# A change to a kernel

A Trainium2 kernel in Tile for eight cores. Each change is traced through the code before it is run; then its result is given, and at the end why.

## The inputs

From the reference program:

~~~python
kernel_name = 'mk_recurrent_d1_jaxref_r4_19575c'
_drawn_inputs = setup_float32
def setup_float32(seed: int=0):
    np.random.seed(seed)
    _w = jnp.asarray
    def _L0_attn_setup():
        import jax, jax.numpy as jnp
        import numpy as np
        def soft_clamp(x, lo, hi, sharpness):
            c = (hi + lo) / 2.0
            r = (hi - lo) / 2.0
            xn = (x - c) / (r + 1e-08)
            return jnp.tanh(xn * sharpness) / sharpness * r + c
        key = jax.random.key(0)
        ks = jax.random.split(key, 7)
        B, L, D, N = (2, 512, 256, 16)
        x = jax.random.normal(ks[0], (B, L, D), dtype=jnp.float32)
        Wdt = jax.random.normal(ks[1], (D, D), dtype=jnp.float32) * 0.02
        bdt = jnp.full((D,), -2.0, dtype=jnp.float32)
        WB = jax.random.normal(ks[2], (N, D), dtype=jnp.float32) * (1.0 / np.sqrt(D))
        WC = jax.random.normal(ks[3], (N, D), dtype=jnp.float32) * (1.0 / np.sqrt(D))
        A_log = jax.random.normal(ks[4], (D, N), dtype=jnp.float32) * 0.1
        Dp = jnp.full((D,), 0.1, dtype=jnp.float32)
        return {'x': x, 'Wdt': Wdt, 'bdt': bdt, 'WB': WB, 'WC': WC, 'A_log': A_log, 'Dp': Dp}
    _L0_attn_in = _L0_attn_setup()
    def _L0_ffn_setup():
        import jax, jax.numpy as jnp
        import numpy as np
        import math
        N_EXP = 8
        TOP_K = 2
        CAPACITY_FACTOR = 1.25
        def _capacity(num_tokens):
            cap = math.floor(TOP_K * CAPACITY_FACTOR * num_tokens / N_EXP)
            cap += cap % 2
            return int(cap)
        key = jax.random.key(0)
        k1, k2, k3, k4 = jax.random.split(key, 4)
        B, C, d = (4, 256, 256)
        x = jax.random.normal(k1, (B, C, d), dtype=jnp.float32)
        w_g = jax.random.normal(k2, (d, N_EXP), dtype=jnp.float32) * 0.02
        c_fc = jax.random.normal(k3, (N_EXP, d, 4 * d), dtype=jnp.float32) * 0.02
        c_proj = jax.random.normal(k4, (N_EXP, 4 * d, d), dtype=jnp.float32) * 0.02
        return {'x': x, 'w_g': w_g, 'c_fc': c_fc, 'c_proj': c_proj}
    _L0_ffn_in = _L0_ffn_setup()
    _d = {'L0_attn_x': _L0_attn_in['x'], 'L0_attn_Wdt': _L0_attn_in['Wdt'], 'L0_attn_bdt': _L0_attn_in['bdt'], 'L0_attn_WB': _L0_attn_in['WB'], 'L0_attn_WC': _L0_attn_in['WC'], 'L0_attn_A_log': _L0_attn_in['A_log'], 'L0_attn_Dp': _L0_attn_in['Dp'], 'L0_ffn_w_g': _L0_ffn_in['w_g'], 'L0_ffn_c_fc': _L0_ffn_in['c_fc'], 'L0_ffn_c_proj': _L0_ffn_in['c_proj']}
    _x0 = _d['L0_attn_x']
    _d['L0_attn_x'] = jax.random.normal(jax.random.fold_in(jax.random.key(0), 1), (4, 1024, 256), dtype=_x0.dtype)
    del _x0
    return _d
def setup_float32(seed=0):
    import zlib
    import numpy as np
    out = dict(_drawn_inputs(seed))
    spreads = {'L0_attn_bdt': (-2.0, 0.6), 'L0_attn_Dp': (0.10000000149011612, 0.6)}
    factors = {'L0_attn_Wdt': 8.0, 'L0_attn_A_log': 8.0}
    for name, (base, spread) in spreads.items():
        noise = np.random.default_rng([zlib.crc32(name.encode()), seed]).standard_normal(out[name].shape)
        drawn = base * np.exp(spread * noise) if base else spread * noise
        out[name] = jnp.asarray(drawn.astype(out[name].dtype))
    for name, factor in factors.items():
        out[name] = (out[name] * factor).astype(out[name].dtype)
    return out
def setup_inputs():
    return {k: jnp.asarray(v).astype(jnp.bfloat16) for k, v in setup_float32(0).items()}
~~~

## The kernel

This version passes the check below. Parts that the changes do not touch are left out, as marked.

~~~python
import numpy as np
import ml_dtypes
from concourse import bass, mybir
from concourse.libnrt import (
    PhysicalAddress,
    get_dma_mask_from_physical,
    logical_to_physical_core_id,
)
from concourse.kernels.custom_comms.operand import DstId, remote_transfer
F32 = mybir.dt.float32
BF16 = mybir.dt.bfloat16
U32 = mybir.dt.uint32
Act = mybir.ActivationFunctionType
Op = mybir.AluOpType
AX = mybir.AxisListType
def input_shard_spec():
    return {
        "L0_ffn_c_fc": (("core_a", "core_b", "hbm"), None, None),
        "L0_ffn_c_proj": (("core_a", "core_b", "hbm"), None, None),
    }
def _consts():
    f = np.zeros((128, 138), np.float32)
# ... lines 23 to 41 left out
def kernel(tc, ins, outs):
    nc = tc.nc
    V, S, G, PE = nc.vector, nc.scalar, nc.gpsimd, nc.tensor
    x = ins["L0_attn_x"]
    Wdt, bdt = ins["L0_attn_Wdt"], ins["L0_attn_bdt"]
    WB, WC = ins["L0_attn_WB"], ins["L0_attn_WC"]
# ... lines 48 to 54 left out
    obuf = nc.dram_tensor("obuf", (8, 128, 1280), BF16)
    c_scr = nc.dram_tensor("c_scr", (16, 1024), BF16)
# ... lines 57 to 60 left out
    with ExitStack() as es:
        P = es.enter_context(tc.sbuf_pool(name="main", bufs=1))
        R2 = es.enter_context(tc.sbuf_pool(name="rot", bufs=2))
        PS = es.enter_context(tc.psum_pool(name="ps", bufs=1))
        def ps(shape, tag, bufs=1, dt=F32):
            return PS.tile(shape, dt, name=tag, tag=tag, bufs=bufs)
        rq = [P.tile([128, 4], F32, name=f"rq{i}") for i in range(2)]
        sq_ = [P.tile([128, 4], F32, name=f"sq{i}") for i in range(2)]
        cnt_all = P.tile([128, 8, 16], F32, name="cnt_all")
        tbr = P.tile([128, 8, 20], F32, name="tbr")
# ... lines 71 to 100 left out
        def spread_wait(sem, n, dst):
            cc.wait_inc(sem, n, acquire=[dst])
# ... lines 103 to 152 left out
        SU = tc.sbuf_pool(name="setup", bufs=1)
        su = SU.__enter__()
        xs = su.tile([128, 8, 256], BF16, name="xs")
# ... lines 156 to 160 left out
        cbs = P.tile([128, 592], BF16, name="cbs")
        S.dma_start(out=cbs[:], in_=cb_d[:, :])
        wdn = su.tile([128, 2, 256], BF16, name="wdn")
        S.dma_start(out=wdn[:], in_=Wdt[:, :].rearrange("(o p) i -> p o i", p=128))
        wbc = su.tile([32, 256], BF16, name="wbc")
        S.dma_start(out=wbc[0:16, :], in_=WB[:, :])
        S.dma_start(out=wbc[16:32, :], in_=WC[:, :])
        cfs = P.tile([128, 138], F32, name="cfs")
        S.dma_start(out=cfs[:], in_=cf_d[:, :])
        wgs = su.tile([128, 2, 8], BF16, name="wgs")
        S.dma_start(out=wgs[:], in_=w_g[:, :].rearrange("(k p) e -> p k e", p=128))
        bdc = su.tile([128, 2], BF16, name="bdc")
        nc.sync.dma_start(out=bdc[:], in_=bdt[:].rearrange("(k d) -> d k", k=2))
        als = su.tile([128, 2, 16], BF16, name="als")
        nc.sync.dma_start(out=als[:, 0, :], in_=A_log[bass.ds(hb * 128, 128), :])
        nc.sync.dma_start(out=als[:, 1, :], in_=A_log[0:128, :])
        tab = P.tile([128, 22], F32, name="tab")
        nc.sync.dma_start(out=tab[:], in_=ct_d[bass.ds(pid * 128, 128), :])
        dps = su.tile([1, 128], BF16, name="dps")
        nc.sync.dma_start(out=dps[:], in_=Dp[bass.ds(hb * 128, 128)].rearrange("(a d) -> a d", a=1))
        fcw = P.tile([128, 2, 1024], BF16, name="fcw")
        nc.sync.dma_start(out=fcw[:], in_=c_fc[0].rearrange("(k p) f -> p k f", p=128))
        cpw = P.tile([128, 8, 256], BF16, name="cpw")
        nc.sync.dma_start(out=cpw[:], in_=c_proj[0].rearrange("(f p) d -> p f d", p=128))
        xo = P.tile([128, 8, 128], BF16, name="xo")
# ... lines 186 to 191 left out
        cst = P.tile([128, 12], F32, name="cst")
# ... lines 193 to 196 left out
        nhalf = P.tile([128, 10], F32, name="nhalf")
        V.memset(nhalf[:], -0.5)
        half = cst[:, 2:10]
        tiny = P.tile([128, 4], F32, name="tiny")
        V.memset(tiny[:], 1e-30)
        zrow = P.tile([8, 128], F32, name="zrow")
        V.memset(zrow[:], 0.0)
        SPL, TNH = Act.Softplus, Act.Tanh
        dum = P.tile([128, 1], F32, name="dum")
        S.activation(out=dum[:], in_=cst[:, 2:3], func=SPL)
        def bc(ap, shape):
            return ap.rearrange("p (j a) -> p j a", a=1).to_broadcast(shape)
        WT = su.tile([128, 2, 288], BF16, name="WT")
        xT = su.tile([128, 2, 1024], BF16, name="xT")
        bst = su.tile([128, 8, 6], F32, name="bst")
        mv = su.tile([128, 8, 2], F32, name="mv")
        rstd = su.tile([128, 8], F32, name="rstd")
        vpe = su.tile([128, 8], F32, name="vpe")
        nmr = su.tile([128, 8], F32, name="nmr")
        xn = su.tile([128, 8, 256], BF16, name="xn")
        xnT = su.tile([128, 2, 1024], BF16, name="xnT")
        bdf = su.tile([128, 2], F32, name="bdf")
# ... lines 219 to 247 left out
        S.copy(out=WT[:, :, 0:256], in_=pw[:])
        S.copy(out=WT[:, :, 256:288], in_=pw2[:])
        S.copy(out=bdf[:], in_=bdc[:])
# ... lines 251 to 287 left out
        idf = su.tile([128, 2, 8], F32, name="idf")
        ixu = P.tile([128, 16], U32, name="ixu")
        tku = P.tile([128, 10], U32, name="tku")
        tk = P.tile([128, 20], F32, name="tk")
        xe = P.tile([128, 10, 256], BF16, name="xe", tag="xeo", bufs=1)
        xeT = P.tile([128, 2, 1280], BF16, name="xeT")
        pk = P.tile([128, 2, 8], F32, name="pk")
        oh = su.tile([128, 2, 8, 8], BF16, name="oh")
        cnt = su.tile([128, 16], F32, name="cnt")
        rk = su.tile([128, 2, 8, 8], F32, name="rk")
        swg = su.tile([128, 8], F32, name="swg")
        lg = su.tile([128, 8, 8], F32, name="lg")
        tmp8 = su.tile([128, 8, 8], F32, name="tmp8")
        v8 = su.tile([128, 8, 8], F32, name="v8")
        i8 = su.tile([128, 8, 8], U32, name="i8")
        dlt = su.tile([128, 8], F32, name="dlt")
        tot = su.tile([128, 2, 8, 8], F32, name="tot")
        V.tensor_copy(out=swg[:], in_=pg)
# ... lines 306 to 309 left out
        V.tensor_tensor(out=lg[:], in0=pl, in1=tmp8[:], op=Op.subtract)
        V.tensor_tensor(out=lg[:], in0=lg[:], in1=bc(rstd[:], [128, 8, 8]), op=Op.mult)
# ... lines 312 to 315 left out
        V.tensor_tensor(out=dlt[:], in0=v8[:, :, 1], in1=v8[:, :, 0], op=Op.subtract)
        V.tensor_copy(out=idf[:], in_=i8[:, :, 0:2].rearrange("p j k -> p k j"))
# ... lines 318 to 322 left out
        thA = P.tile([128, 2, 1024], F32, name="thA")
        scr = su.tile([128, 4096], BF16, name="scr")
        dtO = su.tile([128, 1024], F32, name="dtO")
# ... lines 326 to 347 left out
        Bs = su.tile([128, 8, 16], F32, name="Bs")
        Bb = su.tile([128, 8, 16], BF16, name="Bb")
        Cb = su.tile([128, 8, 16], BF16, name="Cb")
        V.tensor_scalar(out=Bs[:], in0=pbc[:, :, 0:16], scalar1=0.099, scalar2=None, op0=Op.mult)
        V.tensor_copy(out=Bb[:], in_=Bs[:])
        V.tensor_copy(out=Cb[:], in_=pbc[:, :, 16:32])
        Ub = su.tile([128, 8], F32, name="Ub")
        bsq = su.tile([128, 8, 16], F32, name="bsq")
        V.tensor_tensor(out=bsq[:], in0=Bs[:], in1=Bs[:], op=Op.mult)
        V.tensor_reduce(out=Ub[:], in_=bsq[:], axis=AX.X, op=Op.add)
# ... lines 358 to 362 left out
        V.tensor_copy(out=tot[:], in_=ptot[:])
# ... lines 364 to 367 left out
        diag = [P.tile([128, 4, 16, 128], BF16, name=f"diag{H}") for H in range(2)]
        def mkdiag(j):
            G.affine_select(
                out=diag[j // 4][:, j % 4], in_=Bb[:, j, :].rearrange("p (n a) -> p n a", a=1).to_broadcast([128, 16, 128]),
                pattern=[[0, 16], [-1, 128]], compare_op=Op.is_equal, fill=0.0, base=0, channel_multiplier=1,
            )
# ... lines 374 to 377 left out
        V.tensor_copy(out=rk[:].rearrange("p k j e -> p (k j e)"), in_=prk[:])
        As = P.tile([128, 2, 16], F32, name="As")
        A2s = su.tile([128, 2], F32, name="A2s")
        alf = su.tile([128, 2, 16], F32, name="alf")
        a2 = P.tile([128, 1024], F32, name="a2")
        wp = P.tile([128, 2], F32, name="wp")
        kA = -0.5 / (8.0 + 1e-8)
        S.activation(out=alf[:], in_=als[:], func=TNH, scale=0.5 / (5.0 + 1e-8))
        S.activation(out=alf[:], in_=alf[:], func=Act.Exp, scale=10.0)
# ... lines 387 to 394 left out
        nm = su.tile([128, 16], F32, name="nm")
        V.tensor_reduce(out=nm[:], in_=I32.rearrange("p (q n) -> p n q", n=16), axis=AX.X, op=Op.add)
        V.tensor_tensor(out=nm[:], in0=nm[:], in1=alf[:, 1, :], op=Op.mult)
        V.tensor_reduce(out=A2s[:, 0:1], in_=nm[:], axis=AX.X, op=Op.add)
        V.tensor_scalar(out=A2s[:, 1:2], in0=A2s[:, 0:1], scalar1=kA * 0.0505, scalar2=None, op0=Op.mult)
        V.tensor_scalar(out=A2s[:, 0:1], in0=A2s[:, 0:1], scalar1=kA * 0.099, scalar2=None, op0=Op.mult)
        V.tensor_scalar(out=As[:, 0, :], in0=alf[:, 0, :], scalar1=kA * 0.099, scalar2=None, op0=Op.mult)
        V.tensor_scalar(out=As[:, 1, :], in0=alf[:, 0, :], scalar1=kA * 0.0505, scalar2=None, op0=Op.mult)
        S.activation(out=a2[:], in_=thA[:, 0, :], func=TNH, scale=A2s[:, 0:1], bias=A2s[:, 1:2])
        S.activation(out=a2[:], in_=a2[:], func=Act.Exp, scale=32.0)
# ... lines 405 to 407 left out
        S.activation(out=dlt[:], in_=dlt[:], func=Act.Exp)
        w = su.tile([128, 2, 1024], BF16, name="w")
        wsq = xs[:].rearrange("p j d -> p (j d)").rearrange("p (k t) -> p k t", k=2)
        wo = xT[:, 0, :]
        U = P.tile([128, 8], F32, name="U")
        wT = P.tile([128, 8, 128], BF16, name="wT")
# ... lines 414 to 426 left out
        G.tensor_copy(out=wo, in_=w[:, bass.ds(hbg, 1), :])
        a20 = P.tile([128, 8], F32, name="a20")
        G.tensor_copy(out=a20[:], in_=a2[:].rearrange("p (j t) -> p j t", j=8)[:, :, 0])
        for j in range(2, 6):
            mkdiag(j)
        V.tensor_tensor(out=U[:], in0=pU[:], in1=Ub[:], op=Op.mult)
        pz = ps([128, 1], "m")
        PE.matmul(out=pz[:], lhsT=one32.to_broadcast([128, 128]), rhs=wp[:, 0:1], start=True, stop=True)
        tiles = {}
        def T_(nm_, shape, dt=F32):
            if nm_ not in tiles:
                tiles[nm_] = P.tile(shape, dt, name="t_" + nm_)
            return tiles[nm_]
        ge = [P.tile([128, 1], F32, name=f"ge{i}") for i in range(3)]
        def g_surr(js, X, tag, gi, res, slow=False):
            J = len(js)
            n = J * 128
            c0 = js[0] * 128
            g = T_("g", [128, 1024])[:, 0:n]
            if X is None:
                ub = U[:, js[0] : js[0] + J]
                a2f = a2[:, c0 : c0 + n]
            else:
# ... lines 450 to 459 left out
                a2f = a2[:, c0 : c0 + n]
            pb = [ps([128, 512], tag, bufs=2 if tag in ("u", "ffh") else 1) for _ in range(J // 4)]
            for j in range(J):
                if slow and j == 2:
                    yield
                PE.matmul(
# ... lines 466 to 475 left out
            if J == 4 and js[0] == 0:
                G.tensor_copy(out=ge[gi][:], in_=g[:, 511:512])
            pm = ps([128, 8], "m")
            for j in range(J):
                PE.matmul(
                    out=pm[:, j : j + 1], lhsT=g[:, j * 128 : (j + 1) * 128], rhs=wp[:, 0:1],
                    start=(j == 0), stop=(j == J - 1), skip_group_check=True,
                )
            yield
            m2 = P.tile([128, 8], F32, name="m2", tag="m2", bufs=3)
            if X is None:
                V.tensor_scalar(out=m2[:, 0:J], in0=pm[:, 0:J], scalar1=1e-30, scalar2=None, op0=Op.max)
            else:
# ... lines 489 to 491 left out
        def g_newton(js, n2, isr, nm_, res):
            J = len(js)
            if isr is not None:
                bb = T_("bb", [8, 128])[0:J]
                S.activation(out=bb[:], in_=isr[:], func=Act.Copy, bias=-1.0)
            pk_ = P.tile([128, 3, 8], F32, name="nk", tag="nk", bufs=2)
# ... lines 498 to 503 left out
            V.tensor_scalar(out=rho, in0=rho, scalar1=1.0, scalar2=0.0, op0=Op.add, op1=Op.max)
            V.tensor_scalar(out=rho, in0=rho, scalar1=0.98, scalar2=None, op0=Op.min)
            yield
            V.tensor_scalar(out=isq, in0=isq, scalar1=0.05, scalar2=0.05e-8, op0=Op.mult, op1=Op.add)
            V.reciprocal(out=sq, in_=isq)
            if isr is None:
                V.tensor_scalar(out=sq, in0=sq, scalar1=-1.0, scalar2=None, op0=Op.add)
            pr = ps([8, 3, 128], "m")
            for q in range(3):
                PE.matmul(
# ... lines 514 to 516 left out
            yield
            if isr is None:
                rsrc = T_("kap", [8, 128])[0:J]
                d = T_("d", [8, 128])[0:J]
                V.tensor_copy(out=rsrc, in_=pr[0:J, 1, :])
                V.tensor_tensor_scan(out=d[:], data0=rsrc, data1=pr[0:J, 2, :], initial=0.0, op0=Op.mult, op1=Op.min)
            else:
                PH["heavy"] = True
# ... lines 525 to 528 left out
                V.scalar_tensor_tensor(out=c[:], in0=c[:], scalar=-1.0, in1=kap[:], op0=Op.add, op1=Op.subtract)
                V.tensor_tensor_scan(out=d[:], data0=Rr[:], data1=c[:], initial=0.0, op0=Op.mult, op1=Op.min)
                V.tensor_tensor(out=d[:], in0=d[:], in1=kap[:], op=Op.add)
                rsrc = pr[0:J, 1, :]
            first = "tmp" not in tiles
            tmp = T_("tmp", [8, 128])
            if first:
# ... lines 536 to 538 left out
            isn = P.tile([J, 128], F32, name="isn_" + nm_, tag="isn" + str(J), bufs=1 if J == 8 else 2)
            IS = P.tile([J, 129], F32, name="IS_" + nm_)
# ... lines 541 to 547 left out
        def g_factors(js, IS, nm_, last, res):
            J = len(js)
# ... lines 550 to 555 left out
            K = 3 if last else 2
# ... lines 557 to 562 left out
            f = P.tile([128, K, J], F32, name="f_" + nm_)
            r = P.tile([128, K, J], F32, name="r_" + nm_)
            V.tensor_copy(out=f[:].rearrange("p a j -> p (a j)"), in_=pr[:, 0 : K * J])
            V.reciprocal(out=r[:], in_=f[:])
            X = dict(isx=f[:, 0, :], sx=r[:, 0, :], se=r[:, 1, :])
            if last:
                X["s"] = r[:, 2, :]
            else:
                f2 = P.tile([128, 2, J], F32, name="f2_" + nm_)
                r2 = P.tile([128, 2, J], F32, name="r2_" + nm_)
# ... lines 573 to 576 left out
        def part(X, lo, n):
            return {k: v[:, lo : lo + n] for k, v in X.items()}
        a = [
            [P.tile([128, 4, 512], F32, name=f"a{H}{q}", tag="a0t" if H == 0 else f"a1{q}", bufs=4 if H == 0 else 1) for q in range(4)]
            for H in range(2)
        ]
        a0 = P.tile([128, 2, 16, 4], F32, name="a0")
        hend = P.tile([128, 16], F32, name="hend")
        wTs = [[P.tile([128, 4, 128], BF16, name=f"wTs{p}{H}") for H in range(2)] for p in range(2)]
        def scale_w(p, H, X):
            for j in range(4):
                if p == 1:
                    S.activation(out=wTs[p][H][:, j, :], in_=wT[:, H * 4 + j, :], func=Act.Copy, scale=X["isx"][:, j : j + 1])
                    continue
                V.tensor_scalar(
                    out=wTs[p][H][:, j, :], in0=wT[:, H * 4 + j, :], scalar1=X["isx"][:, j : j + 1], scalar2=None,
                    op0=Op.mult,
                )
        def rebase(H, q, X, Xprev, eng=None):
            av = a[H][q][:].rearrange("p n (j t) -> p n j t", j=4)
            s0 = a0[:, H, q * 4 : q * 4 + 4, :]
            if eng is S:
                for j in range(1 - H, 4):
                    S.activation(
                        out=av[:, :, j, 0], in_=s0[:, :, j], func=Act.Copy,
                        scale=X["se"][:, j - 1 : j] if j else Xprev["se"][:, 3:4],
                    )
                return
            G.tensor_tensor(
                out=av[:, :, 1:4, 0], in0=s0[:, :, 1:4],
                in1=X["se"][:, 0:3].rearrange("p (b j) -> p b j", b=1).to_broadcast([128, 4, 3]), op=Op.mult,
            )
            if H == 1:
                G.tensor_tensor(
                    out=av[:, :, 0, 0], in0=s0[:, :, 0], in1=Xprev["se"][:, 3:4].to_broadcast([128, 4]), op=Op.mult
                )
        def agen(H, q):
            for i in range(4):
                n = q * 4 + i
                S.activation(
                    out=a[H][q][:, i, :], in_=dtO[:, H * 512 : (H + 1) * 512], func=TNH,
                    scale=As[:, 0, n : n + 1], bias=As[:, 1, n : n + 1],
                )
            S.activation(out=a[H][q][:], in_=a[H][q][:], func=Act.Exp, scale=16.0)
        def save_a0(H, q):
            av = a[H][q][:].rearrange("p n (j t) -> p n j t", j=4)
            G.tensor_copy(out=a0[:, H, q * 4 : q * 4 + 4, :], in_=av[:, :, :, 0])
        def g_route():
# ... lines 625 to 629 left out
            t16 = su.tile([128, 8, 16], F32, name="t16")
            off = su.tile([128, 2, 8], F32, name="off")
            oall = su.tile([128, 8], F32, name="oall")
# ... lines 633 to 644 left out
            def f16(n):
                return su.tile([128, 16], F32, name=n)
            rs, kp, lo, hi, qq, ix = (f16(n) for n in ("rs", "kp", "lo", "hi", "qq", "ixo"))
            ru = su.tile([128, 16], U32, name="ru")
            tu = su.tile([128, 16], U32, name="tu")
# ... lines 650 to 663 left out
            los = su.tile([128, 2, 4], F32, name="los")
            qs = su.tile([128, 2, 4], F32, name="qs")
# ... lines 666 to 672 left out
            R = thf[:, 1664:2944].rearrange("p (c e v h) -> p c e v h", c=8, e=8, v=2)
# ... lines 674 to 690 left out
            )
            pt = ps([128, 160], "y")
            for c in range(8):
                PE.matmul(
                    out=pt[:], lhsT=ol[:, c, :], rhs=R[:, c].rearrange("p e v h -> p (e v h)"), start=(c == 0), stop=(c == 7)
                )
            yield
            tb = su.tile([128, 8, 20], F32, name="tb")
            V.tensor_copy(out=tb[:].rearrange("p s f -> p (s f)"), in_=pt[:])
            inc = cc.remote_dma_broadcast_einops(tbr[:], tb[:], remote_sem=sems[3], rearrange="R p S F -> S p R F")
            cc.wait_inc(sems[3], inc, acquire=[tbr[:]])
# ... lines 702 to 706 left out
        DLY = 3
        def g_dispatch():
            V.tensor_reduce(out=tk[:], in_=tbr[:].rearrange("p r f -> p f r"), axis=AX.X, op=Op.add)
            V.scalar_tensor_tensor(out=tk[:, 0:10], in0=tk[:, 0:10], scalar=128.0, in1=tk[:, 10:20], op0=Op.mult, op1=Op.add)
            V.tensor_copy(out=tku[:], in_=tk[:, 0:10])
            rows_ = x[:, :, :].rearrange("b t d -> (b t) d")
            for c in range(10):
                G.indirect_dma_start(
                    out=xe[:, c, :], out_offset=None, in_=rows_, in_offset=bass.IndirectOffsetOnAxis(ap=tku[:, c : c + 1], axis=0)
                )
                if c % 2:
                    yield
            sme = P.tile([128, 3, 10], F32, name="sme")
            sm, vr, rse = sme[:, 0, :], sme[:, 1, :], sme[:, 2, :]
            ND = 4
            bse = P.tile([128, ND, 6], F32, name="bse")
            mve = P.tile([128, ND, 2], F32, name="mve")
            for c in range(ND, 10):
                S.activation(out=scr[:, (c % 8) * 256 : (c % 8) * 256 + 256], in_=xe[:, c, :], func=Act.Copy, accum_out=sm[:, c : c + 1])
            S.activation(out=sm[:, ND:], in_=sm[:, ND:], func=Act.Copy, scale=-1.0 / 256.0)
            for c in range(ND, 10):
                S.activation(
                    out=scr[:, (c % 8) * 256 : (c % 8) * 256 + 256], in_=xe[:, c, :], func=Act.Square,
                    bias=sm[:, c : c + 1], accum_out=vr[:, c : c + 1],
                )
            S.activation(out=rse[:, ND:], in_=vr[:, ND:], func=Act.Copy, scale=1.0 / 256.0, bias=1e-5)
            agen(1, 3)
            yield
            yield
            for c in range(ND):
                V.bn_stats(out=bse[:, c, :], in_=xe[:, c, :])
                if c % 2:
                    yield
            for c in range(ND):
                V.bn_aggr(out=mve[:, c, :], in_=bse[:, c, :])
            V.tensor_scalar(out=sm[:, 0:ND], in0=mve[:, :, 0], scalar1=-1.0, scalar2=None, op0=Op.mult)
            V.tensor_scalar(out=rse[:, 0:ND], in0=mve[:, :, 1], scalar1=1e-5, scalar2=None, op0=Op.add)
            for _ in range(DLY):
                yield
            G.tensor_tensor(out=rse, in0=rse, in1=nhalf[:], op=Op.pow)
            G.tensor_tensor(out=sm, in0=sm, in1=rse, op=Op.mult)
            yield
            for c in (4, 0, 5, 1, 6, 2, 7, 3, 8, 9):
                if c >= 5:
                    S.activation(
                        out=xe[:, c, :], in_=xe[:, c, :], func=Act.Identity, scale=rse[:, c : c + 1], bias=sm[:, c : c + 1]
                    )
                else:
                    G.tensor_scalar(
                        out=xe[:, c, :], in0=xe[:, c, :], scalar1=rse[:, c : c + 1], scalar2=sm[:, c : c + 1],
                        op0=Op.mult, op1=Op.add,
                    )
            yield
            yield
            S.activation(out=dum[:], in_=cst[:, 2:3], func=Act.Gelu)
        def xe_t(g):
            g0, gn = ((0, 4), (4, 4), (8, 2))[g]
            for k in range(2):
                pt = ps([128, 512], "ffh", bufs=2, dt=BF16)
                for c in range(gn):
                    PE.transpose(
                        out=pt[:, c * 128 : (c + 1) * 128], in_=xe[:, g0 + c, k * 128 : (k + 1) * 128], identity=Ib
                    )
                (S.copy if k else V.tensor_copy)(out=xeT[:, k, g0 * 128 : (g0 + gn) * 128], in_=pt[:, 0 : gn * 128])
        hts = {}
        def ff_h(g, f):
            if f == 0:
                hts[g] = LT.tile([128, 8, 512], BF16, name="ht", tag="ht", bufs=2)
            c0, cn = ((0, 512), (512, 512), (1024, 256))[g]
            pf = ps([128, 512], "ffh", bufs=2)
            for k in range(2):
                PE.matmul(
                    out=pf[:, 0:cn], lhsT=fcw[:, k, f * 128 : (f + 1) * 128], rhs=xeT[:, k, c0 : c0 + cn],
                    start=(k == 0), stop=(k == 1),
                )
            S.activation(out=hts[g][:, f, 0:cn], in_=pf[:, 0:cn], func=Act.Gelu)
        def ff_o(c):
            po = ps([128, 2, 128], "ffo")
            g, cc_ = c // 4, c % 4
            for f in range(8):
                PE.matmul(
                    out=po[:].rearrange("p h d -> p (h d)"), lhsT=hts[g][:, f, cc_ * 128 : (cc_ + 1) * 128], rhs=cpw[:, f, :],
                    start=(f == 0), stop=(f == 7),
                )
            S.copy(out=ob2[:, :, c, :], in_=po[:])
        def send_part(c0, c1):
            k = c0 // 4
            spread_send(
                lambda r: obuf[r, :, c0 * 128 : c1 * 128],
                lambda q: ob2[:, q % 2, c0:c1, :].rearrange("p c d -> p (c d)"), sems[4], sems[5 + k],
            )
        def send_o():
            send_part(8, 10)
            spread_wait(sems[4], 48, obuf[:, :, :])
        def sent_o():
            for k in range(3):
                cc.wait_inc(sems[5 + k], 16, acquire_for_writing=[ob2[:]], block_collective=True)
        hu = [[(lambda g=g, f=f: ff_h(g, f)) for f in range(8)] for g in range(3)]
        ou = [[(lambda c=c: ff_o(c)) for c in range(g * 4, min(g * 4 + 4, 10))] for g in range(3)]
        xe_ts = [(lambda g=g: xe_t(g)) for g in range(3)]
        units = xe_ts[:2] + hu[0] + xe_ts[2:]
        for g in (1, 2):
# ... lines 809 to 812 left out
            if g == 2:
                units.insert(len(units) - 6, lambda: send_part(0, 4))
                units.append(lambda: send_part(4, 8))
        units += ou[2] + [send_o]
        def g_units(k):
            while units:
                for _ in range(min(5 if PH.get("heavy") else k, len(units))):
                    units.pop(0)()
                yield
        def g_collect():
            orow = obuf[:, :, :].rearrange("e p (c d) -> (e p c) d", d=128)
            for j in range(8):
                PH["hcv"] = True
                for k in range(2):
                    c = k * 8 + j
                    G.indirect_dma_start(
                        out=Gt[:, k, j, :], out_offset=None, in_=orow,
                        in_offset=bass.IndirectOffsetOnAxis(ap=ixu[:, c : c + 1], axis=0),
                    )
                yield
            PH["hcv"] = False
# ... lines 834 to 857 left out
        def g_init():
# ... lines 859 to 871 left out
            is1h[0], is1h[1] = is1, P.tile([4, 128], F32, name="is1h1")
            yield
            V.tensor_copy(out=is1h[1][:], in_=pi[:])
        def adv(*gens):
            alive = False
            for g in gens:
                if next(g, "end") != "end":
                    alive = True
            return alive
        gi, gr = g_init(), g_route()
        adv(gi)
        pwT = ps([128, 8, 128], "ffo", dt=BF16)
        for j in range(8):
            PE.transpose(out=pwT[:, j, :], in_=wo[:, j * 128 : (j + 1) * 128], identity=Ib)
# ... lines 886 to 889 left out
        V.reciprocal(out=wp[:, 1:2], in_=pz[:])
        V.tensor_tensor(out=wp[:, 0:1], in0=wp[:, 0:1], in1=wp[:, 1:2], op=Op.mult)
        adv(gi)
        V.tensor_copy(out=wT[:], in_=pwT[:])
# ... lines 894 to 901 left out
        adv(gr)
        while X1h[0] is None:
            adv(gi)
        DpX = P.tile([128, 8, 128], BF16, name="DpX")
        def g_misc():
            scale_w(0, 1, X1h[1])
            pd = ps([128, 128], "m")
            PE.matmul(out=pd[:], lhsT=cbs[0:1, 256:384], rhs=dps[:], start=True, stop=True)
            pc = ps([16, 1024], "ffo", dt=BF16)
            for j in range(8):
                PE.transpose(out=pc[:, j * 128 : (j + 1) * 128], in_=Cb[:, j, :], identity=Ib)
            yield
            dpb = su.tile([128, 128], BF16, name="dpb")
            V.tensor_copy(out=dpb[:], in_=pd[:])
            CT = su.tile([16, 1024], BF16, name="CT")
# ... lines 917 to 927 left out
        msk = P.tile([128, 512], F32, name="msk")
        e1, s2X, Xnh = [None, None], [None, None], [None, None]
        def g_e1(H):
            res = []
            yield from g_surr(list(range(H * 4, H * 4 + 4)), X1h[H], "m", 1, res, True)
            e1[H] = P.tile([128, 4], F32, name=f"e1{H}")
            V.tensor_copy(out=e1[H][:], in_=res[0])
        def g_refine(H, gram, lat):
            js = list(range(H * 4, H * 4 + 4))
            X = X1h[H]
            if H == 1:
                yield
            if H == 1:
                V.tensor_copy(out=sq_[H][:], in_=gram[:, 0:4])
            else:
                V.tensor_tensor(
                    out=msk[:].rearrange("p (j t) -> p j t", j=4), in0=gram[:].rearrange("p (j t) -> p j t", j=4),
                    in1=I32.rearrange("p (a t) -> p a t", a=1).to_broadcast([128, 4, 128]), op=Op.mult,
                )
                V.tensor_reduce(out=sq_[H][:], in_=msk[:].rearrange("p (j t) -> p j t", j=4), axis=AX.X, op=Op.add)
            pair_send(rq[H][:], sq_[H][:], sems[H])
            for _ in range(lat):
                yield
            n2 = P.tile([128, 4], F32, name=f"n2_{H}")
            G.tensor_tensor(out=n2[:], in0=sq_[H][:], in1=rq[H][:], op=Op.add)
            G.tensor_tensor(out=n2[:], in0=n2[:], in1=X["sx2"], op=Op.mult)
            G.tensor_tensor(out=n2[:], in0=n2[:], in1=tiny[:, 0:4], op=Op.add)
            yield
            res = []
            yield from g_newton(js, n2[:], is1h[H][0:4, :], f"n{H}", res)
            isn, ISn = res
            yield
            r = P.tile([128, 4], F32, name=f"r{H}")
            res = []
            gf = g_factors(js, ISn, f"n{H}", False, res)
            next(gf)
            V.reciprocal(out=r[:], in_=e1[H][:])
            V.tensor_tensor(out=r[:], in0=r[:], in1=n2[:], op=Op.mult)
            yield
            yield from gf
            Xn = res[0]
            if H == 1:
                Xn["prev"] = Xnh[0]
            Xnh[H] = Xn
            res = []
            yield from g_surr(js, Xn, "m", 2, res)
            em = res[0]
            V.tensor_tensor(out=em, in0=em, in1=r[:], op=Op.mult)
            res = []
            yield from g_newton(js, em, isn, f"s{H}", res)
            IS2 = res[1]
            yield
            res = []
            yield from g_factors(js, IS2, f"s{H}", True, res)
            s2X[H] = res[0]
            scale_w(1, H, s2X[H])
        steps = [(p, H, n) for p in range(2) for H in range(2) for n in range(16)]
        pus, hs, hcs, grams, pys, hq = {}, {}, {}, {}, {}, {}
        def pe_u(i):
            p, H, n = steps[i]
            pu = ps([128, 512], "u", bufs=2)
            for j in range(4):
                PE.matmul(
                    out=pu[:, j * 128 : (j + 1) * 128], lhsT=wTs[p][H][:, j, :], rhs=diag[H][:, j, n, :],
                    start=(j == 0), stop=(j == 3), skip_group_check=True,
                )
            pus[i] = pu
        def pe_gram(i):
            p, H, n = steps[i]
            if n == 0:
                grams[H] = ps([128, 512], "g")
            h = hs[i]
            if H == 1:
                for j in range(4):
                    PE.matmul(
                        out=grams[1][:, j : j + 1], lhsT=hq[i][:, j * 128 : (j + 1) * 128], rhs=Ob[:, 0:1],
                        start=(n == 0 and j == 0), stop=(n == 15 and j == 3), skip_group_check=True,
                    )
                return
            for j in range(4):
                sl = slice(j * 128, (j + 1) * 128)
                PE.matmul(
                    out=grams[H][:, sl], lhsT=h[:, sl], rhs=h[:, sl], start=(n == 0 and j == 0),
                    stop=(n == 15 and j == 3), skip_group_check=True,
                )
        def pe_y(i):
            p, H, n = steps[i]
            if n == 0:
                pys[H] = ps([128, 512], "gy"[1 - H])
            for j in range(4):
                sl = slice(j * 128, (j + 1) * 128)
                PE.matmul(
                    out=pys[H][:, sl], lhsT=hcs[i][:, sl], rhs=Ib, start=(n == 0 and j == 0),
                    stop=(n == 15 and j == 3), skip_group_check=True,
                )
        def dve_scan(i):
            p, H, n = steps[i]
            h = R2.tile([128, 512], BF16, name="h", tag="h", bufs=4)
            V.tensor_tensor_scan(
                out=h[:], data0=a[H][n // 4][:, n % 4, :], data1=pus[i][:],
                initial=0.0 if H == 0 else hend[:, n : n + 1], op0=Op.mult, op1=Op.add,
            )
            hs[i] = h
            if p == 0 and H == 1:
                hq[i] = R2.tile([128, 512], BF16, name="hc", tag="hc", bufs=4)
                G.tensor_tensor(out=hq[i][:], in0=h[:], in1=h[:], op=Op.mult)
            if H == 0:
                (G.tensor_copy if p == 0 else S.copy)(out=hend[:, n : n + 1], in_=h[:, 511:512])
        def mul_c(i, eng):
            p, H, n = steps[i]
            hc = R2.tile([128, 512], BF16, name="hc", tag="hc", bufs=4)
            eng.tensor_tensor(out=hc[:], in0=hs[i][:], in1=cbcs[H, n - n % 4][:, n % 4, :], op=Op.mult)
            hcs[i] = hc
        LT = None
        cbcs = {}
        def load_c(k):
            if k >= 8 or k in cbcs:
                return
            H_, n_ = k // 4, (k % 4) * 4
            t = LT.tile([128, 4, 512], BF16, name="cbc", tag="cbc", bufs=2)
            nc.sync.dma_start(
                out=t[:], in_=bass.AP(c_scr, n_ * 1024 + H_ * 512, [[0, 128], [1024, 4], [1, 512]])
            )
            cbcs[H_, n_] = cbcs[k] = t
        save_a0(0, 0)
        rebase(0, 0, X1h[0], X1h[0])
        pe_u(0)
        rest_a = [(0, 2), (0, 3), (1, 0), (1, 1), (1, 2)]
        for H, q in rest_a:
            agen(H, q)
# ... lines 1058 to 1063 left out
        def close_ffn():
            while "gates" not in PH:
                if PH.get("gu") is not None:
                    if not adv(PH["gu"]):
                        PH["gu"] = None
                    continue
                if "gc" not in PH:
                    PH["gc"] = g_collect()
                while PH["gc"] is not None and adv(PH["gc"]):
                    pass
                PH["gc"] = None
                PH["cdone"] = 47
                PH["gates"] = [g_gate(0), g_gate(1)]
        def open_out():
            nonlocal cc, cc_cm, sems
            sent_o()
            cc_cm.__exit__(None, None, None)
            gats.extend(
                [diag[0][:, 2 * i_ + k].rearrange("p n t -> p (n t)").rearrange("p (r f) -> p r f", r=4) for k in range(2)]
                for i_ in range(2)
            )
            cc_cm = tc.collective(replica_groups=[list(range(8))], shared_outs=gats[0] + gats[1], sems=4)
            cc = cc_cm.__enter__()
            sems = cc.sems
            oint.extend(P.tile([128, 4, 4, 256], BF16, name=f"oint{i_}", tag="a0t", bufs=4) for i_ in range(2))
        def out_sum(H):
            sl = slice(H * 4, H * 4 + 4)
            pv = pys[H][:].rearrange("p (j d) -> p j d", j=4)
            tv = msk[:].rearrange("p (j d) -> p j d", j=4)
            V.tensor_tensor(out=tv, in0=pv, in1=mg[:, sl], op=Op.mult)
            V.tensor_tensor(out=ob[H][:], in0=tv, in1=mf[:, sl], op=Op.add)
        def out_send(H):
            gt = gats[H]
            root_send(ob[H][:].rearrange("p j d -> p (j d)"), lambda r: gt[r // 4][:, r % 4, :], sems[H * 2 : H * 2 + 2], gt)
        def out_store(H):
            gt = gats[H]
            ov = oint[H][:].rearrange("p b j (h d) -> p b h j d", h=2)
            gvs = [g.rearrange("p (b h) (j d) -> p b h j d", b=2, j=4) for g in gt]
            for b in range(4):
                for h in range(2):
                    (S.copy if H == 0 or (b % 2 and h) else V.tensor_copy)(out=ov[:, b, h], in_=gvs[b // 2][:, b % 2, h])
                eng = nc.sync if b % 2 == 0 or H == 0 else S
                eng.dma_start(
                    out=out[b].rearrange("(j p) d -> p j d", p=128)[:, H * 4 : H * 4 + 4, :], in_=oint[H][:, b, :, :]
                )
        PH = {"hc": lambda n: V if PH["hcv"] or (i >= 48 and n % 3 == 2) or i >= 57 else G, "hcv": False}
        for i in range(64):
            p, H, n = steps[i]
            if n % 4 == 2:
                q = n // 4 + 1
                if q < 4:
                    nH, np_, nq = H, p, q
                else:
                    nH, np_, nq = 1 - H, p + H, 0
                if np_ < 2 and not (p == 0 and H == 1 and q == 4):
                    if np_ == 0 and nH == 0:
                        pass
# ... lines 1121 to 1125 left out
            dve_scan(i)
            if p == 1:
                mul_c(i, PH["hc"](n))
            if i + 1 < 64 and steps[i + 1][2] != 0:
                pe_u(i + 1)
            if p == 0:
                if H == 0 and n >= 1:
                    pe_gram(i - 1)
                elif H == 1 and n >= 2:
                    pe_gram(i - 2)
            elif n >= 2:
                pe_y(i - 2)
            PH["fill"](i) if "fill" in PH else None
            if p == 0 and n == 15:
                if H == 1:
                    pe_gram(i - 1)
                pe_gram(i)
            if p == 1 and n == 15:
                pe_y(i - 1)
                pe_y(i)
            if i == 15:
                adv(gm) if False else None
                PH["r0"] = g_refine(0, grams[0], 2)
                PH["chain"] = [PH["r0"]]
            if i == 31:
                PH["r1"] = g_refine(1, grams[1], 3)
                PH["chain"] = [PH["r0"], PH["r1"]]
            if i == 0:
                for q in range(1, 4):
                    save_a0(0, q)
                    rebase(0, q, X1h[0], X1h[0])
            if i < 16:
                for g in G1:
                    adv(g)
                if i >= 1:
                    adv(gm)
                if i == 1:
                    gd = g_dispatch()
                if gd is not None:
                    adv(gd)
                if i == 5:
                    ge1 = g_e1(0)
                if i == 10:
                    ge1 = g_e1(1)
                if ge1 is not None:
                    adv(ge1)
            else:
                PH["heavy"] = False
                if i < 62:
                    adv(*PH["chain"])
                if gd is not None and not adv(gd):
                    gd = None
                    if LT is None:
                        pass
                if gd is None and "gu" not in PH:
                    SU.__exit__(None, None, None)
                    LT = es.enter_context(tc.sbuf_pool(name="late", bufs=1))
                    ob2 = P.tile([128, 2, 10, 128], BF16, name="ob2", tag="xeo", bufs=1)
                    Gt = LT.tile([128, 2, 8, 128], BF16, name="Gt")
                    mo = LT.tile([128, 8, 128], BF16, name="mo")
                    mf = LT.tile([128, 8, 128], F32, name="mf")
                    mg = LT.tile([128, 8, 128], F32, name="mg")
                    PH["gu"] = g_units(2)
                    load_c(0)
                    load_c(1)
                if "gu" in PH and PH["gu"] is not None:
                    if not adv(PH["gu"]):
                        PH["gu"] = None
                        PH["sent"] = i
                if p == 1 and n % 4 == 3:
                    load_c(H * 4 + n // 4 + 2)
                if "sent" in PH and i >= PH["sent"] + 5 and "gc" not in PH:
                    PH["gc"] = g_collect()
                    PH["gg"] = None
                if "gc" in PH and PH["gc"] is not None:
                    if not adv(PH["gc"]):
                        PH["gc"] = None
                        PH["cdone"] = i
# ... lines 1204 to 1206 left out
                    adv(PH["gates"][1])
            if i + 1 < 64 and steps[i + 1][2] == 0:
                if (p, H) == (0, 0):
                    pe_u(i + 1)
                elif (p, H) == (0, 1):
                    while s2X[0] is None:
                        adv(*PH["chain"])
                    rebase(0, 0, s2X[0], s2X[0], S)
                    pe_u(i + 1)
                else:
                    while s2X[1] is None:
                        adv(*PH["chain"])
                    rebase(1, 0, s2X[1], s2X[0], S)
                    pe_u(i + 1)
            if i == 63 and "gates" not in PH:
                close_ffn()
            if "gates" in PH and i >= 48 and "opened" not in PH:
                open_out()
                PH["opened"] = i
            if "gd0" not in PH and "gates" in PH and "opened" in PH and (i == 63 or not adv(PH["gates"][0])):
                while adv(PH["gates"][0]):
                    pass
                PH["gd0"] = i
            if "g0" not in PH and "gd0" in PH and (i == 63 or i >= PH["gd0"] + 4):
                out_sum(0)
                PH["g0"] = i
            if "g0" in PH and "s0" not in PH and (i == 63 or i >= max(56, PH["g0"] + 1)):
                out_send(0)
                PH["s0"] = i
# ... lines 1236 to 1238 left out
            if i == 63:
                while adv(PH["gates"][1]):
                    pass
                out_sum(1)
                out_send(1)
                if "st0" not in PH:
                    out_store(0)
                out_store(1)
        cc_cm.__exit__(None, None, None)
~~~

## The check

Each version is built for the chip and then run in the instruction-level simulator with its race detector on. The run must end, and the outputs must be finite and agree with the reference within bounds. A version can fail by a data race, a semaphore race, a deadlock, NaN or inf, wrong values, a read of memory that it has not written, or a refusal by the build. The simulator fills memory that was never written with NaN and refuses most reads of bytes that still belong to an earlier tile. Tile gives a tile its slot at its first write; tiles of one tag take their slots in the order in which the code first writes them, while other ready work may be reordered; a deadlock over slots is found when the kernel is built.

## Change 1, to the kernel above

~~~diff
--- before.py
+++ after.py
@@ -482,6 +482,8 @@
                     start=(j == 0), stop=(j == J - 1), skip_group_check=True,
                 )
             yield
+            if slow:
+                yield
             m2 = P.tile([128, 8], F32, name="m2", tag="m2", bufs=3)
             if X is None:
                 V.tensor_scalar(out=m2[:, 0:J], in0=pm[:, 0:J], scalar1=1e-30, scalar2=None, op0=Op.max)
@@ -695,6 +697,7 @@
                     out=pt[:], lhsT=ol[:, c, :], rhs=R[:, c].rearrange("p e v h -> p (e v h)"), start=(c == 0), stop=(c == 7)
                 )
             yield
+            yield
             tb = su.tile([128, 8, 20], F32, name="tb")
             V.tensor_copy(out=tb[:].rearrange("p s f -> p (s f)"), in_=pt[:])
             inc = cc.remote_dma_broadcast_einops(tbr[:], tb[:], remote_sem=sems[3], rearrange="R p S F -> S p R F")
@@ -767,7 +770,7 @@
                     PE.transpose(
                         out=pt[:, c * 128 : (c + 1) * 128], in_=xe[:, g0 + c, k * 128 : (k + 1) * 128], identity=Ib
                     )
-                (S.copy if k else V.tensor_copy)(out=xeT[:, k, g0 * 128 : (g0 + gn) * 128], in_=pt[:, 0 : gn * 128])
+                (S.copy if k or g else V.tensor_copy)(out=xeT[:, k, g0 * 128 : (g0 + gn) * 128], in_=pt[:, 0 : gn * 128])
         hts = {}
         def ff_h(g, f):
             if f == 0:
@@ -936,8 +939,6 @@
             js = list(range(H * 4, H * 4 + 4))
             X = X1h[H]
             if H == 1:
-                yield
-            if H == 1:
                 V.tensor_copy(out=sq_[H][:], in_=gram[:, 0:4])
             else:
                 V.tensor_tensor(
@@ -985,13 +986,26 @@
         pus, hs, hcs, grams, pys, hq = {}, {}, {}, {}, {}, {}
         def pe_u(i):
             p, H, n = steps[i]
-            pu = ps([128, 512], "u", bufs=2)
+            if (8 <= i < 32 or 36 <= i < 48) and i % 3 == 2:
+                pu = ps([128, 512], "y" if p == 0 else "g")
+            else:
+                pu = ps([128, 512], "u", bufs=2)
             for j in range(4):
                 PE.matmul(
                     out=pu[:, j * 128 : (j + 1) * 128], lhsT=wTs[p][H][:, j, :], rhs=diag[H][:, j, n, :],
                     start=(j == 0), stop=(j == 3), skip_group_check=True,
                 )
             pus[i] = pu
+        unext = [0]
+        def ensure_u(upto):
+            while unext[0] <= min(upto, 63):
+                k = unext[0]
+                p, H, n = steps[k]
+                if p == 1 and n == 0 and (p, H) not in opened:
+                    return
+                pe_u(k)
+                unext[0] += 1
+        opened = set()
         def pe_gram(i):
             p, H, n = steps[i]
             if n == 0:
@@ -1051,7 +1065,7 @@
             cbcs[H_, n_] = cbcs[k] = t
         save_a0(0, 0)
         rebase(0, 0, X1h[0], X1h[0])
-        pe_u(0)
+        ensure_u(0)
         rest_a = [(0, 2), (0, 3), (1, 0), (1, 1), (1, 2)]
         for H, q in rest_a:
             agen(H, q)
@@ -1106,7 +1120,7 @@
                 eng.dma_start(
                     out=out[b].rearrange("(j p) d -> p j d", p=128)[:, H * 4 : H * 4 + 4, :], in_=oint[H][:, b, :, :]
                 )
-        PH = {"hc": lambda n: V if PH["hcv"] or (i >= 48 and n % 3 == 2) or i >= 57 else G, "hcv": False}
+        PH = {"hc": lambda n: V if (PH["hcv"] and n % 3) or (i >= 48 and n % 3 == 2) or i >= 61 else G, "hcv": False}
         for i in range(64):
             p, H, n = steps[i]
             if n % 4 == 2:
@@ -1126,8 +1140,7 @@
             dve_scan(i)
             if p == 1:
                 mul_c(i, PH["hc"](n))
-            if i + 1 < 64 and steps[i + 1][2] != 0:
-                pe_u(i + 1)
+            ensure_u(i + 2 if 6 <= i < 46 else i + 1)
             if p == 0:
                 if H == 0 and n >= 1:
                     pe_gram(i - 1)
@@ -1136,19 +1149,17 @@
             elif n >= 2:
                 pe_y(i - 2)
             PH["fill"](i) if "fill" in PH else None
-            if p == 0 and n == 15:
-                if H == 1:
-                    pe_gram(i - 1)
+            if i == 15:
                 pe_gram(i)
             if p == 1 and n == 15:
                 pe_y(i - 1)
                 pe_y(i)
             if i == 15:
                 adv(gm) if False else None
-                PH["r0"] = g_refine(0, grams[0], 2)
+                PH["r0"] = g_refine(0, grams[0], 3)
                 PH["chain"] = [PH["r0"]]
-            if i == 31:
-                PH["r1"] = g_refine(1, grams[1], 3)
+            if i == 32:
+                PH["r1"] = g_refine(1, grams[1], 4)
                 PH["chain"] = [PH["r0"], PH["r1"]]
             if i == 0:
                 for q in range(1, 4):
@@ -1159,11 +1170,11 @@
                     adv(g)
                 if i >= 1:
                     adv(gm)
-                if i == 1:
+                if i == 3:
                     gd = g_dispatch()
                 if gd is not None:
                     adv(gd)
-                if i == 5:
+                if i == 4:
                     ge1 = g_e1(0)
                 if i == 10:
                     ge1 = g_e1(1)
@@ -1188,7 +1199,7 @@
                     PH["gu"] = g_units(2)
                     load_c(0)
                     load_c(1)
-                if "gu" in PH and PH["gu"] is not None:
+                if "gu" in PH and PH["gu"] is not None and i != 31:
                     if not adv(PH["gu"]):
                         PH["gu"] = None
                         PH["sent"] = i
@@ -1207,17 +1218,21 @@
                     adv(PH["gates"][1])
             if i + 1 < 64 and steps[i + 1][2] == 0:
                 if (p, H) == (0, 0):
-                    pe_u(i + 1)
+                    ensure_u(i + 1)
                 elif (p, H) == (0, 1):
                     while s2X[0] is None:
                         adv(*PH["chain"])
                     rebase(0, 0, s2X[0], s2X[0], S)
-                    pe_u(i + 1)
+                    opened.add((1, 0))
+                    ensure_u(i + 1)
+                    pe_gram(30)
+                    pe_gram(31)
                 else:
                     while s2X[1] is None:
                         adv(*PH["chain"])
                     rebase(1, 0, s2X[1], s2X[0], S)
-                    pe_u(i + 1)
+                    opened.add((1, 1))
+                    ensure_u(i + 1)
             if i == 63 and "gates" not in PH:
                 close_ffn()
             if "gates" in PH and i >= 48 and "opened" not in PH:
~~~

### Trace

1. The hunks in order.
 - `g_surr`: one more yield between the `pm` matmuls and their read when `slow` (PSUM tag "m").
 - `g_route`: one more yield between the `pt` matmuls (tag "y") and the copy to `tb`, before the `sems[3]` broadcast.
 - `xe_t`: the copies with g > 0, k = 0 move from Vector to Scalar.
 - `g_refine`: H == 1 loses its first yield.
 - `pe_u`: some tiles take tag "y" or "g". `ensure_u`, `unext` and `opened` are new, and the first call is replaced.
 - `PH["hc"]`: different engine choice for `mul_c`.
 - Main loop: lookahead of up to two; `pe_gram(30)`, `pe_gram(31)` moved to the end of trip 31; latencies 3 and 4; r1 created at trip 32; `gd` at 3; `ge1` at 4; units skip trip 31; `opened` set at the two boundaries.

2. Slow surrogate. `ge1 = g_e1(1)` replaces the first generator at i = 10. Could `e1[0]` still be None? Formerly `g_e1(0)` had trips 5..9, five advances, and the passing code later reads `e1[0][:]`, so five sufficed. Now trips 4..9 give six for one more yield. `g_e1(1)` has trips 10..15, six advances, against at most six needed. The unseen part of `g_surr` is unchanged. Both fit, the second possibly with no spare.

3. Starting at 4 might overlap another user of the shared tile `T_("g")`. `g_misc` calls `scale_w(0, 1, X1h[1])` on its first advance at i = 1, so `g_init` has passed its surrogates by then. `r0` first advances at i = 16, after trip 15. No second surrogate is interleaved. For `pm`, no other generator first writes an "m" tile between the slow `pm` matmuls and their Vector read, so the longer hold makes no cycle.

4. Route and dispatch. Does `V.tensor_reduce(out=tk[:], in_=tbr...)` still follow `cc.wait_inc(sems[3], inc, acquire=[tbr[:]])` in the code? It formerly ran at i = 1 after G1 advanced, so the wait was traced by i = 1. With one more yield it is traced by i = 2 at the latest, and the read is now at i = 3. G1's construction is left out, but the loop advances it once per trip. This gains one trip.

5. Dispatch by hand from i = 3. The gathers yield at trips 3..7. `agen(1, 3)` is at 8, with a second yield at 9. bn_stats runs at 10 and 11, the aggregates at 12, with DLY yields at 12, 13, 14. The power is at 15, normalisation at 16, a yield at 17, Gelu and end at 18. `a[1][3]` is first scanned at i = 28, and its lookahead rebase falls at i = 26, where n = 10. Both follow 8. `SU.__exit__` moves from trip 16 to 18, so no setup tile is used later relative to its closing; `gm` and G1 still stop at 15.

6. `xe_t`: `S.copy` reads bf16 in PSUM and writes SBUF. The Trainium skill's PSUM page allows ScalarE reads of any dtype at element alignment. The k = 1 copy has the same form. Legal.

7. `pe_u` tags. In pass 0 the "y" tiles are i = 8, 11, ..., 29. In pass 1 the "g" tiles are 38, 41, 44, 47. Both tags hold one bank and exist already. The visible tags are u 2, ffh 2, and g, y, m, ffo one each: eight banks, unchanged.

8. Who else holds "y"? `pt` of `g_route` is written and copied by trip 2 (step 4), while `pe_u(8)` is issued at trip 6. `pys[0]` is opened by `pe_y(32)` at i = 34, after `dve_scan(29)`. Consecutive y tiles: `pe_u(11)` is issued at trip 9, after `dve_scan(8)`. No reader of an old y tile depends on the new one.

9. Who else holds "g"? `grams[0]` is read at i = 16 and `grams[1]` opens at i = 18 through `pe_gram(16)`. The "g" choice for `pe_u` first appears at `pe_u(38)`, issued at i = 36. By then `V.tensor_copy(out=sq_[H][:], in_=gram[:, 0:4])` has been traced at i = 32. The last, `pe_u(47)`, is issued at i = 45 and scanned at 47; `pys[1]` opens with `pe_y(48)` at i = 50. Each new owner begins with `start=(j == 0)`, which clears the bank's written bits, so no sum mixes with another.

10. "u" depth. At trip 6, after `dve_scan(6)`, tiles 7 (u) and 8 (y) are issued. At trip 7, tile 9 (u) is issued. At trip 8, tile 10 (u) makes two live u tiles. In 32..35 all are u: after `dve_scan(32)`, 33 and 34 are live, exactly two. At 46 the lookahead returns to one.

11. Boundaries of `ensure_u`. At i = 30, upto = 32 stops at k = 32 because (1, 0) is not opened. At the end of trip 31, `s2X[0]` exists, `opened.add((1, 0))` runs and tile 32 is issued before `dve_scan(32)`. At i = 45, upto = 47. At i = 47, k = 48 waits for (1, 1) and is then issued. At 62, upto = 63. Every index is issued once, before its scan. `PH["opened"]` is a separate dictionary key.

12. Tile 16 is now issued at i = 14. `wTs[0][1]` comes from `g_misc` at i = 1. `diag[1]` needs `mkdiag` of 4..7; 4 and 5 are shown, the calls for 6 and 7 are left out. If those calls sat in a generator step at trip 14 or 15 there would be an unwritten read; the printed lines show nothing placing them so late.

13. Gram H = 1. Trip 31 runs `pe_gram(29)`, then the end block runs 30 and 31, the latter with `stop`. `g_refine(1, ...)` is created at trip 32 and its first advance reads the complete sum. `hq[30]` and `hq[31]` are two of four "hc" buffers, read before `mul_c(32)`'s tile needs a third. In trip 15, 14 and 15 are both still issued. Every product is counted once.

14. r1 starting at 32: `Xnh[0]` is set, since r0 reached `s2X[0]` in trip 31. The `while s2X[1] is None` loop finishes r1 at trip 47, so its `pair_send` on `sems[1]` precedes `open_out`, which needs i >= 48. The body of `pair_send` is left out and unchanged.

15. Later FFN. Units start at 18 and skip 31; collection and gates move a few trips later. If they are unfinished at 63, `close_ffn` drains them, and the `i == 63` alternatives run `open_out`, sum and send in order. `gats` overlays `diag[0]`, whose last use is `pe_u(47)`, before 48.

16. `mul_c` on GpSimd for more trips uses only SBUF operands (`hs`, `cbcs`, `hc`), so the PSUM ban does not bite.

17. Weighing. The riskiest new access is the borrowed "g" bank for `pe_u(38)`, closed by the `sq_` copy at trip 32 and `pys[1]` opening at trip 50. The remaining doubt is tile 16 moved ahead of unseen `mkdiag` calls, and the exact fit of `g_e1(1)`. No printed line leads to a failure, so the forecast is a pass.

Verdict before the run: it passes the check (chance of passing: 84 in 100).

### Result

The version passed the check.

## Why change 1 passed

A near version read memory that it had not written, or went out of bounds:

~~~text
concourse.bass_interp.WorkerFailure: Worker process crashed during simulation: 2 (exit code 1), 3 (exit code 1), 8 (exit code 1)
Worker 2 raised RuntimeError: Attempt to read data for sbuf tensor tbr_112 (id: 11) accessed memory that's uninitialized
(The other workers' errors are in this exception's `raised`, and on stderr.)
~~~

From that version to this one:

~~~diff
--- before.py
+++ after.py
@@ -1171,5 +1171,5 @@
                 if i >= 1:
                     adv(gm)
-                if i == 1:
+                if i == 3:
                     gd = g_dispatch()
                 if gd is not None:
~~~

The place most easily broken was the first read of `tbr`. It is filled by the peers' pushes of `cc.remote_dma_broadcast_einops(tbr[:], tb[:], remote_sem=sems[3], ...)`. `cc.wait_inc(sems[3], inc, acquire=[tbr[:]])` holds no engine; of this core's reads and writes of `tbr`, it makes only those that come later in the code wait for the count. So the generator holding the wait must pass it before `g_dispatch` emits `V.tensor_reduce(out=tk[:], in_=tbr[:]...)`.

The change adds a yield before that broadcast, so the wait is emitted one advance later. In the near version `if i == 1:` created `gd` and advanced it in trip 1. Its worker 2 stopped with "sbuf tensor tbr_112 ... uninitialized": the reduce was emitted ahead of the wait, likely by that one trip, and nothing held it for the pushes. The message names the tensor but not the instruction; the reduce is the first printed read.

With `if i == 3:` the generators in `G1` have had the advances of trips 2 and 3 as well, and the wait comes first in the code. The rule comes from the tools' settled facts on `wait_inc`; the failure comes from the message. The original kernel kept `i == 1` safely because it had one yield fewer.

The trace in hindsight. Step 4 decided it: it placed the wait by trip 2 and the read at trip 3. The near run fits that count, since the read at trip 1 failed. Step 4 rested on the left-out construction of `G1` and on the original's passing; step 2 took its yield counts from the original too, with `g_surr` partly unseen. Step 12 left open whether `mkdiag` for 6 and 7 comes before tile 16 at trip 14, and step 17 the fit of `g_e1(1)`; the pass settles both for the simulator. Step 17 ranked the borrowed "g" bank first, though the near version's fault lay at `tbr`. The chip was not run.

To carry over. When a yield is added before a `cc.wait_inc`, recount the trip at which each interleaved generator first reads the acquired buffer, because only reads emitted after the wait are held for the count.
